# A change to a kernel

A Trainium2 kernel in Tile for eight cores. Each change is traced through the code before it is run; then its result is given, and at the end why.

## The reference

~~~python
import numpy as np
import jax
import jax.numpy as jnp
def _softmax(x, axis=-1):
    return jax.nn.softmax(x, axis=axis)
def _gelu(x):
    return jax.nn.gelu(x, approximate=True)
def _silu(x):
    return jax.nn.silu(x)
def _sigmoid(x):
    return jax.nn.sigmoid(x)
def _layernorm(x, axis=-1, eps=1e-05):
    m = jnp.mean(x, axis=axis, keepdims=True)
    v = jnp.var(x, axis=axis, keepdims=True)
    return (x - m) / jnp.sqrt(v + eps)
def _scatter_add(tgt, idx, src, axis=0):
    return tgt.at[idx].add(src)
def _segment_sum(src, seg, n):
    return jax.ops.segment_sum(src, seg, n)
kernel_name = 'mk_seq_preln_d1_jaxref_r2_fc97ed'
def setup_float32(seed: int=0):
    np.random.seed(seed)
    _w = jnp.asarray
    def _L0_attn_setup():
        import jax, jax.numpy as jnp
        import numpy as np
        EPS = 1e-08
        def unit_projection(x):
            f = jnp.fft.fft(x)
            f = f / (jnp.abs(f) + EPS)
            return jnp.fft.ifft(f).real
        def bind(a, b):
            return jnp.fft.ifft(jnp.fft.fft(a) * jnp.fft.fft(b)).real
        def unbind(s, a):
            return jnp.fft.ifft(jnp.fft.fft(s) * jnp.conj(jnp.fft.fft(a))).real
        key = jax.random.key(0)
        B, S, D = (4, 2048, 512)
        ks = jax.random.split(key, 7)
        scale = 1.0 / np.sqrt(D)
        x = jax.random.normal(ks[0], (B, S, D), dtype=jnp.float32)
        Wq = jax.random.uniform(ks[1], (D, D), jnp.float32, -scale, scale)
        bq = jax.random.uniform(ks[2], (D,), jnp.float32, -scale, scale)
        Wk = jax.random.uniform(ks[3], (D, D), jnp.float32, -scale, scale)
        bk = jax.random.uniform(ks[4], (D,), jnp.float32, -scale, scale)
        Wv = jax.random.uniform(ks[5], (D, D), jnp.float32, -scale, scale)
        bv = jax.random.uniform(ks[6], (D,), jnp.float32, -scale, scale)
        return {'x': x, 'Wq': Wq, 'bq': bq, 'Wk': Wk, 'bk': bk, 'Wv': Wv, 'bv': bv}
    _L0_attn_in = _L0_attn_setup()
    def _L0_ffn_setup():
        import jax, jax.numpy as jnp
        import numpy as np
        DIM = 512
        DEPTH = 7
        PAR = 8
        N_NODES = 2 ** (DEPTH + 1) - 1
        WIDTH = PAR * N_NODES
        key = jax.random.key(0)
        k1, k2, k3, k4 = jax.random.split(key, 4)
        init_k = float(np.sqrt(1.0 / DIM))
        init_k2 = float(np.sqrt(1.0 / ((DEPTH + 1) * PAR)))
        oldx = jax.random.normal(k1, (4, 1024, DIM), dtype=jnp.float32)
        W_in = jax.random.uniform(k2, (WIDTH, DIM), jnp.float32, -init_k, init_k)
        b_in = jax.random.uniform(k3, (WIDTH,), jnp.float32, -init_k, init_k)
        W_out = jax.random.uniform(k4, (DIM, WIDTH), jnp.float32, -init_k2, init_k2)
        return {'oldx': oldx, 'W_in': W_in, 'b_in': b_in, 'W_out': W_out}
    _L0_ffn_in = _L0_ffn_setup()
    _d = {'L0_attn_x': _L0_attn_in['x'], 'L0_attn_Wq': _L0_attn_in['Wq'], 'L0_attn_bq': _L0_attn_in['bq'], 'L0_attn_Wk': _L0_attn_in['Wk'], 'L0_attn_bk': _L0_attn_in['bk'], 'L0_attn_Wv': _L0_attn_in['Wv'], 'L0_attn_bv': _L0_attn_in['bv'], 'L0_ffn_W_in': _L0_ffn_in['W_in'], 'L0_ffn_b_in': _L0_ffn_in['b_in'], 'L0_ffn_W_out': _L0_ffn_in['W_out']}
    _x0 = _d['L0_attn_x']
    _d['L0_attn_x'] = jax.random.normal(jax.random.fold_in(jax.random.key(0), 1), (2, 4096, 512), dtype=_x0.dtype)
    del _x0
    return _d
def reference_float32(L0_attn_x, L0_attn_Wq, L0_attn_bq, L0_attn_Wk, L0_attn_bk, L0_attn_Wv, L0_attn_bv, L0_ffn_W_in, L0_ffn_b_in, L0_ffn_W_out):
    def _L0_attn_ref(x, Wq, bq, Wk, bk, Wv, bv):
        import jax, jax.numpy as jnp
        import numpy as np
        EPS = 1e-08
        def unit_projection(x):
            f = jnp.fft.fft(x)
            f = f / (jnp.abs(f) + EPS)
            return jnp.fft.ifft(f).real
        def bind(a, b):
            return jnp.fft.ifft(jnp.fft.fft(a) * jnp.fft.fft(b)).real
        def unbind(s, a):
            return jnp.fft.ifft(jnp.fft.fft(s) * jnp.conj(jnp.fft.fft(a))).real
        query = unit_projection(jnp.einsum('bsd,ed->bse', x, Wq) + bq)
        keys = unit_projection(jnp.einsum('bsd,ed->bse', x, Wk) + bk)
        values = unit_projection(jnp.einsum('bsd,ed->bse', x, Wv) + bv)
        x_k = bind(keys, values)
        s = jnp.cumsum(x_k, axis=1)
        out = unbind(s, query)
        return out
    def _L0_ffn_ref(oldx, W_in, b_in, W_out):
        import jax, jax.numpy as jnp
        import numpy as np
        DIM = 512
        DEPTH = 7
        PAR = 8
        N_NODES = 2 ** (DEPTH + 1) - 1
        WIDTH = PAR * N_NODES
        x = oldx.reshape(-1, DIM)
        B = x.shape[0]
        logits = x @ W_in.T + b_in
        decisions = (logits > 0).astype(jnp.int32).reshape(B, PAR, N_NODES)
        acts = jax.nn.silu(logits).reshape(B, PAR, N_NODES)
        current = jnp.zeros((B, PAR), dtype=jnp.int32)
        dmap = jax.nn.one_hot(current, N_NODES, dtype=acts.dtype)
        for d in range(DEPTH):
            cur_platform = 2 ** d - 1
            next_platform = 2 ** (d + 1) - 1
            moves = jnp.take_along_axis(decisions, current[..., None], axis=2)[..., 0]
            current = (current - cur_platform) * 2 + moves + next_platform
            dmap = dmap + jax.nn.one_hot(current, N_NODES, dtype=acts.dtype)
        masked = acts * jax.lax.stop_gradient(dmap)
        out = masked.reshape(B, WIDTH) @ W_out.T
        return out.reshape(oldx.shape)
    x = L0_attn_x
    x = x + _L0_attn_ref(_layernorm(x, axis=-1), L0_attn_Wq, L0_attn_bq, L0_attn_Wk, L0_attn_bk, L0_attn_Wv, L0_attn_bv)
    x = x + _L0_ffn_ref(_layernorm(x, axis=-1), L0_ffn_W_in, L0_ffn_b_in, L0_ffn_W_out)
    return x
_drawn_inputs = setup_float32
def setup_float32(seed=0):
    import zlib
    import numpy as np
    out = dict(_drawn_inputs(seed))
    spreads = {}
    factors = {'L0_ffn_b_in': 5.354}
    for name, (base, spread) in spreads.items():
        noise = np.random.default_rng([zlib.crc32(name.encode()), seed]).standard_normal(out[name].shape)
        drawn = base * np.exp(spread * noise) if base else spread * noise
        out[name] = jnp.asarray(drawn.astype(out[name].dtype))
    for name, factor in factors.items():
        out[name] = (out[name] * factor).astype(out[name].dtype)
    return out
def setup_inputs():
    return {k: jnp.asarray(v).astype(jnp.bfloat16) for k, v in setup_float32(0).items()}
def reference(**inputs):
    out = reference_float32(**{k: v.astype(jnp.float32) for k, v in inputs.items()})
    return jax.tree.map(lambda v: v.astype(jnp.bfloat16), out)
~~~

## The kernel

This version passes the check below. Parts that the changes do not touch are left out, as marked.

~~~python
import ml_dtypes
import numpy as np
import concourse.bass as bass
import concourse.tile as tile
from concourse import mybir
from concourse.libnrt import PhysicalAddress
from concourse.replica_groups import get_dma_mask_from_physical, logical_to_physical_core_id
BF = mybir.dt.bfloat16
HF = mybir.dt.float16
F32 = mybir.dt.float32
ALU = mybir.AluOpType
ACTF = mybir.ActivationFunctionType
# ... lines 13 to 15 left out
D = 512
# ... lines 17 to 20 left out
NG = 2
NJ = 4
NT = 8
# ... lines 24 to 71 left out
def _carry_tables():
    m = np.zeros((8, NG, 8, NJ, NT, 128))
    for pid in range(8):
        base = pid - pid % 4
        for g in range(NG):
            for j in range(NJ):
                for gg in range(g + 1):
                    for r in range(base, base + 4):
                        if gg < g or r < pid:
                            m[pid, gg, r, :, g * NJ + j, :] = 1
# ... lines 82 to 138 stand in the diff
    x_d = ins["L0_attn_x"]
    out_d = outs[0]
    fwd, inv = _dft_tables()
    anc_i, anc_l, r_i, r_l = _tree_tables()
    tri = np.triu(np.ones((128, 128)))
    onecol = np.zeros((128, NJ, NJ))
    for j in range(NJ):
        onecol[:, j, j] = 1
    small = np.concatenate([np.eye(128), tri, anc_i, anc_l, onecol.reshape(128, -1)], axis=1)
# ... lines 148 to 152 left out
    c_carry = nc.inline_tensor(_bf(_carry_tables()), name="c_carry")
    from contextlib import ExitStack
    with ExitStack() as st:
# ... lines 156 to 168 stand in the diff
        seq = nc.sync.snap(pid % 4)
        x_sb = [C([128, NJ, D], BF, f"x{g}") for g in range(NG)]
        wraw = {n: wpool.tile([128, 4, D], BF, name=f"wr{n}", tag="wr") for n in "kvq"}
        wfix = {n: wpool.tile([128, 4, D], HF, name=f"wf{n}", tag="wf") for n in "kvq"}
        wcol = {n: C([128, 4], F32, f"wc{n}") for n in "kvq"}
        bcol = {n: C([128, 4, 1], BF, f"bc{n}") for n in "kvq"}
        fw_sb = C([128, 2, D], HF, "fw")
        iv_sb = C([128, 4, D // 2], HF, "iv")
        idh_sb = C([128, 128], HF, "idh")
        sm_sb = C([128, 4 * 128 + NJ * NJ], BF, "sm")
        r_sb = C([128, 2], F32, "r")
# ... lines 180 to 213 left out
        anc_sb = [sm_sb[:, 256:384], sm_sb[:, 384:512]]
        one_sb = sm_sb[:, 512 : 512 + NJ * NJ].rearrange("p (j c) -> p j c", j=NJ)
        eps_ln = C([128, 1], F32, "eps_ln")
        nc.vector.memset(eps_ln[:], LN_EPS)
        eps_u = C([128, 1], F32, "eps_u")
        nc.vector.memset(eps_u[:], EPS)
        tiny = C([128, 1], F32, "tiny")
# ... lines 221 to 228 stand in the diff
        rs1 = [C([128, NJ], F32, f"rs1{g}") for g in range(NG)]
        xnT = [C([128, NJ, 4, 128], HF, f"xnT{g}") for g in range(NG)]
        kv = [C([128, NJ, D], HF, f"kv{g}") for g in range(NG)]
        qn = [C([128, NJ, D], HF, f"qn{g}") for g in range(NG)]
        tot = [C([NJ, D], HF, f"tot{g}") for g in range(NG)]
        tall = C([8 * NT, D], HF, "tall")
        wmine = C([128, 2048], BF, "wmine")
        wall = C([128, 8, 2048], BF, "wall")
        x2 = x_sb
        mv2 = [C([128, NJ, 2], F32, f"mv2{g}") for g in range(NG)]
        rs2 = [C([128, NJ], F32, f"rs2{g}") for g in range(NG)]
        xn2T = [C([128, 4, NJ * 128], BF, f"xn2T{g}") for g in range(NG)]
        msk = [C([128, 16, NJ * 128], BF, "msk0"), None]
        batches = [("", [])]
        sets = {"log": "natural_log_exp_and_others", "silu": "silu_and_others"}
        def after(ins_, other):
            tc.add_manual_dep(
                ins_.ins, other.ins.name,
                mybir.DependencyInfo(mybir.DependencyClass.NoSync, mybir.DependencyReason.DATA),
                reason="activation tables",
            )
        def act(kind, *a, **k):
            if batches[-1][0] != kind:
                load = nc.scalar.preload_act_table_set(sets[kind])
                for other in batches[-1][1]:
                    after(load, other)
                batches.append((kind, [load]))
            ins_ = nc.scalar.activation(*a, **k)
# ... lines 257 to 263 stand in the diff
        def transposes(tp, src):
            for k in range(4):
# ... lines 266 to 272 stand in the diff
                nc.gpsimd.tensor_tensor(wf[:, 2:4, D - 1 : D], bc[:, 0:2, :], bc[:, 2:4, :], ALU.subtract)
            def shift(k):
# ... lines 275 to 288 stand in the diff
                def mms(h=h, box=box):
                    pa = box["pa"] = psb.tile([128, 2, D], F32, name="pbig", tag="pbig")
                    for mm in range(2):
                        m = 2 * h + mm
                        for par in range(2):
                            for k in range(2):
                                nc.tensor.matmul(
                                    pa[:, mm, par * 256 : (par + 1) * 256],
                                    wf[:, 2 * par + k, m * 128 : (m + 1) * 128],
                                    fw_sb[:, k, par * 256 : (par + 1) * 256],
                                    start=(k == 0), stop=(k == 1),
                                )
                def evac(m, box=box):
                    nc.scalar.copy(
# ... lines 303 to 314 stand in the diff
                nc.vector.bn_stats(box["bs"][:], src)
            def ve():
# ... lines 317 to 351 stand in the diff
            def add(eng):
                q = box["sq"]
                eng.tensor_tensor(q[:, :, 1:256], q[:, :, 1:256], q[:, :, 257:512], ALU.add)
# ... lines 355 to 373 stand in the diff
                x = a()[:, im] if i == 1 else a()[:, rr]
                eng.tensor_tensor(box[f"t{i}"][:, 0:255], x, b()[:, im], ALU.mult)
            def first():
                box[key] = dst()
                tt(box[key][:, re], a()[:, re], b()[:, re], ALU.mult)
                tt(box[key][:, im], a()[:, im], b()[:, rr], ALU.mult)
            def second():
                d = box[key]
# ... lines 382 to 393 stand in the diff
                project(g, j, "k", pb[:, 0, :])
                project(g, j, "v", pb[:, 1, :])
            def raw():
                box["raw"] = ework.tile([128, 2, D], BF, name="raw2", tag="raw2")
                nc.scalar.copy(box["raw"][:], box["pb"][:])
# ... lines 399 to 422 stand in the diff
                nc.scalar.copy(box["raw"][:], box["pb"][:])
# ... lines 424 to 442 stand in the diff
                    inc = cc.remote_dma_broadcast_einops(
# ... lines 444 to 459 stand in the diff
                    else:
                        c = k - 4
# ... lines 462 to 468 stand in the diff
                        )
# ... lines 470 to 477 stand in the diff
                    inc = cc.remote_dma_broadcast_einops(
# ... lines 479 to 504 stand in the diff
                        start=(k < 2), stop=(k >= 2),
                    )
            def halves():
                u = box["u"] = ework.tile([128, D], HF, name="u", tag="u")
                eo = box["eo"]
                tt(u[:, 0:256], eo[:, 0:256], eo[:, 256:512], ALU.add)
                tt(u[:, 256:512], eo[:, 0:256], eo[:, 256:512], ALU.subtract)
            def norm():
                box["xn2"] = ework.tile([128, D], BF, name="xn2", tag="xn2")
                nc.vector.tensor_scalar(
# ... lines 515 to 542 stand in the diff
                    box["pb"] = psb.tile([128, 2, D], F32, name="pbig", tag="pbig")
                for k in range(4):
                    o = k * 256 + c * 128
                    nc.tensor.matmul(
                        box["pb"][:, c, :], wall[:, t, o : o + 128], xn2T[g][:, k, :], start=(k == 0), stop=(k == 3)
                    )
            def silu(c):
                if c == 0:
                    box["ac"] = work.tile([128, 2, D], BF, name="ac", tag="ac")
                act("silu", box["ac"][:, c, :], box["pb"][:, c, :], ACTF.Silu, bias=bi_sb[:, c, t : t + 1])
            def decide():
# ... lines 554 to 586 stand in the diff
                        wall[:, c // 2, 1024 + (c % 2) * 512 : 1024 + (c % 2 + 1) * 512],
                        start=(c == 0), stop=(c == 15),
# ... lines 589 to 597 stand in the diff
            pc = g * NJ + j
            if True:
                for arm in tc.SwitchCoreId([POOL, SP], n=128):
# ... lines 601 to 603 left out
                    mask = get_dma_mask_from_physical(arm.pa.phys, root)
                    cc.remote_dma(
                        gath[:, pc, rank, :], y, remote_sem=cc.sems[pc],
                        pid=pa.pnc, routing_id=pa.rid, dma_engine_mask=mask,
                    )
                    if rank == 0:
                        total = 0
                        for r in range(8):
                            src = logical_to_physical_core_id(arm.logical - rank + r, 0)
                            total += get_dma_mask_from_physical(src, root).bit_count()
# ... lines 614 to 632 stand in the diff
                one.fn()
        print("plan", max(a.end for a in att), max(f.end for f in f0), max(o.end for o in o0), [round(a.end, 1) for a in kvs + qs + att])
        early_st.close()
# ... lines 636 to 643 stand in the diff
                    send(0, j, gath, cc)
# ... lines 645 to 652 stand in the diff
~~~

## The check

Each version is built for the chip and then run in the instruction-level simulator with its race detector on. The run must end, and the outputs must be finite and agree with the reference within bounds. A version can fail by a data race, a semaphore race, a deadlock, NaN or inf, wrong values, a read of memory that it has not written, or a refusal by the build. The simulator fills memory that was never written with NaN and refuses most reads of bytes that still belong to an earlier tile. Tile gives a tile its slot at its first write; tiles of one tag take their slots in the order in which the code first writes them, while other ready work may be reordered; a deadlock over slots is found when the kernel is built.

## Change 1, to the kernel above

~~~diff
--- before.py
+++ after.py
@@ -82,57 +82,82 @@
                         elif r == pid:
                             m[pid, gg, r, :j, g * NJ + j, :] = 1
     return m.reshape(8, 8 * NT, NT, 128)
+RANKS = {
+    "fk": 90, "fv": 85, "fq": 30, "ex0": 60, "ex1": 20, "sw": 30, "f0": -100, "o0": -120,
+    **{f"ln{t}": 40 if t < 4 else 20 for t in range(8)},
+    **{f"kv{t}": 40 if t < 4 else 0 for t in range(8)},
+    **{f"q{t}": 30 if t < 4 else 0 for t in range(8)},
+    **{f"at{t}": 30 if t < 4 else 0 for t in range(8)},
+}
 class Step:
-    def __init__(self, eng, cost, fn, deps, take, give, rank, at):
+    def __init__(self, eng, cost, fn, deps, take, give, at, job):
         self.eng, self.cost, self.fn, self.deps = eng, cost, fn, deps
-        self.take, self.give, self.rank, self.at = take, give, rank, at
+        self.take, self.give, self.at, self.job = take, give, at, job
         self.start = self.end = None
 class Plan:
     LAG = 0.12
-    def __init__(self, slots):
+    SLACK = 0.1
+    def __init__(self, slots, ranks):
         self.steps = []
-        self.slots = {k: [0.0] * n for k, n in slots.items()}
-    def add(self, eng, cost, fn, deps=(), take=(), give=(), rank=0.0, at=0.0):
-        one = Step(eng, cost, fn, [d for d in deps if d is not None], take, give, rank, at)
+        self.slots = slots
+        self.ranks = ranks
+        self.job = ""
+    def add(self, eng, cost, fn, deps=(), take=(), give=(), at=0.0):
+        one = Step(eng, cost, fn, [d for d in deps if d is not None], take, give, at, self.job)
         self.steps.append(one)
         return one
     def order(self):
+        slots = {k: [0.0] * n for k, n in self.slots.items()}
         users = {id(one): [] for one in self.steps}
+        waits = {id(one): len(one.deps) for one in self.steps}
         for one in self.steps:
+            one.start = one.end = None
             for d in one.deps:
                 users[id(d)].append(one)
-        tail = {}
+        tail, prio, ready = {}, {}, {}
         for one in reversed(self.steps):
-            tail[id(one)] = one.cost + max([self.LAG + tail[id(u)] for u in users[id(one)]], default=0.0)
-        free = {}
-        left = list(self.steps)
+            i = id(one)
+            tail[i] = one.cost + max([self.LAG + tail[id(u)] for u in users[i]], default=0.0)
+            prio[i] = tail[i] + self.ranks.get(one.job, 0.0)
+            ready[i] = one.at
+        open_ = {}
+        for one in self.steps:
+            if not waits[id(one)]:
+                open_.setdefault(one.eng, []).append(one)
+        free, left = {}, len(self.steps)
         while left:
-            best = None
-            for one in left:
-                if any(d.end is None for d in one.deps):
+            pick = None
+            for eng, ones in open_.items():
+                now = free.get(eng, 0.0)
+                cands = []
+                for one in ones:
+                    t = max(ready[id(one)], now)
+                    for r in one.take:
+                        t = max(t, min(slots[r]) + self.LAG if slots[r] else 1e9)
+                    cands.append((t, -prio[id(one)], one))
+                if not cands:
                     continue
-                if any(not self.slots[r] for r in one.take):
-                    continue
-                ready = max(
-                    [one.at, free.get(one.eng, 0.0)]
-                    + [d.end + (self.LAG if d.eng != one.eng else 0.06) for d in one.deps]
-                    + [min(self.slots[r]) + self.LAG for r in one.take]
-                )
-                key = (round(ready, 2), -(tail[id(one)] + one.rank))
-                slot = best.get(one.eng) if best else None
-                if best is None:
-                    best = {}
-                if slot is None or key < slot[0]:
-                    best[one.eng] = (key, ready, one)
-            _, ready, one = min(best.values(), key=lambda b: b[0])
+                lim = min(c[0] for c in cands) + (self.SLACK if eng != "-" else 0.0)
+                c = min((c for c in cands if c[0] <= lim), key=lambda c: (c[1], c[0]))
+                if pick is None or c[0] < pick[0]:
+                    pick = c
+            t, _, one = pick
+            assert t < 1e8, "no slot"
             for r in one.take:
-                self.slots[r].remove(min(self.slots[r]))
-            one.start, one.end = ready, ready + one.cost
+                slots[r].remove(min(slots[r]))
+            one.start, one.end = t, t + one.cost
             if one.eng != "-":
                 free[one.eng] = one.end
             for r in one.give:
-                self.slots[r].append(one.end)
-            left.remove(one)
+                slots[r].append(one.end)
+            open_[one.eng].remove(one)
+            for u in users[id(one)]:
+                i = id(u)
+                ready[i] = max(ready[i], one.end + (self.LAG if u.eng != one.eng else 0.06))
+                waits[i] -= 1
+                if not waits[i]:
+                    open_.setdefault(u.eng, []).append(u)
+            left -= 1
         return sorted(self.steps, key=lambda one: (one.start, one.end))
 def kernel(tc, ins, outs):
     nc = tc.nc
@@ -156,13 +181,15 @@
         const = st.enter_context(tc.tile_pool(name="const", bufs=1))
         work = st.enter_context(tc.tile_pool(name="work", bufs=2))
         psb = st.enter_context(tc.tile_pool(name="psb", bufs=2, space=bass.MemoryType.PSUM))
-        ps1 = st.enter_context(tc.tile_pool(name="ps1", bufs=1, space=bass.MemoryType.PSUM))
+        ps1 = st.enter_context(tc.tile_pool(name="ps1", bufs=4, space=bass.MemoryType.PSUM))
+        def bank(shape, dt):
+            return ps1.tile(shape, dt, name="bank", tag="bank")
         early_st = ExitStack()
         early = early_st.enter_context(tc.tile_pool(name="early", bufs=1))
         ework = early_st.enter_context(tc.tile_pool(name="ework", bufs=3))
         wpool = early_st.enter_context(tc.tile_pool(name="wpool", bufs=2))
         EARLY = {"win", "wout", "fw", "iv", "wmine"} | {p + n for p in ("wr", "wf", "A") for n in "kvq"}
-        EARLY |= {"xn0", "xn1", "xn2"} | {p + str(g) for p in ("xnT", "kv", "qn") for g in range(NG)}
+        EARLY |= {"xn0", "xn1", "xn2", "xn3"} | {p + str(g) for p in ("xnT", "kv", "qn") for g in range(NG)}
         def C(shape, dt, name):
             return (early if name in EARLY else const).tile(shape, dt, name=name, tag=name)
         pid = nc.sync.partition_id()
@@ -221,8 +248,8 @@
         nc.vector.memset(tiny[:], TINY)
         expo = C([128, NJ], F32, "expo")
         nc.gpsimd.memset(expo[:], -0.5)
-        xns = [C([128, D], HF, f"xn{i}") for i in range(3)]
-        for i in range(3):
+        xns = [C([128, D], HF, f"xn{i}") for i in range(4)]
+        for i in range(4):
             nc.gpsimd.memset(xns[i][:, D - 1 : D], 1.0)
         A = {n: C([128, 4, D], HF, f"A{n}") for n in "kvq"}
         mv1 = [C([128, NJ, 2], F32, f"mv1{g}") for g in range(NG)]
@@ -257,7 +284,7 @@
             after(ins_, batches[-1][1][0])
             batches[-1][1].append(ins_)
             return ins_
-        plan = Plan({"pbig": 2, "pout": 2, "tp": 1, "pc": 1, "kv": 3, "q": 2, "att": 3, "xn0": 1, "xn1": 1, "xn2": 1, "ac": 2, "wr": 2})
+        plan = Plan({"pbig": 2, "bank": 4, "kv": 3, "q": 2, "att": 3, "xn": 4, "ac": 2}, RANKS)
         P, S, V, G, N = "PE", "ACT", "DVE", "POOL", "-"
         tt = nc.vector.tensor_tensor
         re, im, rr = slice(0, NF), slice(NF, D), slice(1, 256)
@@ -266,7 +293,7 @@
                 nc.tensor.transpose(
                     tp[:, k, :], src[:, k * 128 : (k + 1) * 128], idh_sb[:] if src.dtype == HF else ident
                 )
-        def fold(n, at, rank):
+        def fold(n, at):
             w, wf, bc = wraw[n], wfix[n], bcol[n]
             def edge():
                 nc.gpsimd.tensor_tensor(wf[:, 0:2, D - 1 : D], bc[:, 0:2, :], bc[:, 2:4, :], ALU.add)
@@ -275,14 +302,14 @@
                 nc.vector.tensor_scalar(
                     wf[:, k, 0 : D - 1], wf[:, k, 0 : D - 1], wcol[n][:, k : k + 1], None, ALU.subtract
                 )
-            a = plan.add(V, 0.6, lambda: tt(wf[:, 0:2, :], w[:, 0:2, :], w[:, 2:4, :], ALU.add), rank=rank, at=at)
+            a = plan.add(V, 0.6, lambda: tt(wf[:, 0:2, :], w[:, 0:2, :], w[:, 2:4, :], ALU.add), at=at)
             a = plan.add(
-                V, 0.6, lambda: tt(wf[:, 2:4, :], w[:, 0:2, :], w[:, 2:4, :], ALU.subtract), [a], rank=rank, at=at
-            )
-            a = plan.add(V, 0.07, lambda: nc.vector.tensor_copy(wcol[n][:], wf[:, :, D - 1]), [a], rank=rank)
-            b = plan.add(G, 0.3, edge, [a], rank=rank)
+                V, 0.6, lambda: tt(wf[:, 2:4, :], w[:, 0:2, :], w[:, 2:4, :], ALU.subtract), [a], at=at
+            )
+            a = plan.add(V, 0.07, lambda: nc.vector.tensor_copy(wcol[n][:], wf[:, :, D - 1]), [a])
+            b = plan.add(G, 0.3, edge, [a])
             for k in range(4):
-                a = plan.add(V, 0.26, lambda k=k: shift(k), [a], rank=rank)
+                a = plan.add(V, 0.26, lambda k=k: shift(k), [a])
             done = []
             for h in range(2):
                 box = {}
@@ -303,12 +330,12 @@
                         A[n][:, m, :].rearrange("p (r q c) -> p q r c", r=2, q=2),
                         box["pa"][:, m % 2, :].rearrange("p (q r c) -> p q r c", q=2, r=2),
                     )
-                c = plan.add(P, 1.6, mms, [a, b], ["pbig"], rank=rank)
-                c = plan.add(S, 0.48, lambda m=2 * h, evac=evac: evac(m), [c], rank=rank)
-                c = plan.add(S, 0.48, lambda m=2 * h + 1, evac=evac: evac(m), [c], give=["pbig"], rank=rank)
+                c = plan.add(P, 1.6, mms, [a, b], ["pbig"])
+                c = plan.add(S, 0.48, lambda m=2 * h, evac=evac: evac(m), [c])
+                c = plan.add(S, 0.48, lambda m=2 * h + 1, evac=evac: evac(m), [c], give=["pbig"])
                 done.append(c)
             return done
-        def stats(src, mv, rs, j, deps, rank, at=0.0):
+        def stats(src, mv, rs, j, deps, at=0.0):
             box = {}
             def bn():
                 box["bs"] = work.tile([128, 6], F32, name="bs", tag="bs", bufs=8)
@@ -317,35 +344,35 @@
                 nc.vector.bn_aggr(mv[:, j, :], box["bs"][:])
                 box["ve"] = work.tile([128, 1], F32, name="ve", tag="ve", bufs=8)
                 nc.vector.tensor_scalar(box["ve"][:], mv[:, j, 1:2], LN_EPS, None, ALU.add)
-            a = plan.add(V, 0.6, bn, deps, rank=rank, at=at)
-            a = plan.add(V, 0.2, ve, [a], rank=rank)
+            a = plan.add(V, 0.6, bn, deps, at=at)
+            a = plan.add(V, 0.2, ve, [a])
             return plan.add(
                 G, 0.4, lambda: nc.gpsimd.tensor_tensor(rs[:, j : j + 1], box["ve"][:], expo[:, 0:1], ALU.pow),
-                [a], rank=rank,
-            )
-        def ln1(g, j, at, rank):
-            a = stats(x_sb[g][:, j, :], mv1[g], rs1[g], j, [], rank, at)
+                [a],
+            )
+        def ln1(g, j, at):
+            a = stats(x_sb[g][:, j, :], mv1[g], rs1[g], j, [], at)
             box = {}
             def norm():
-                xn = xns[j % 3]
+                xn = box["xn"] = xns[(g * NJ + j) % 4]
                 nc.vector.tensor_scalar(
                     xn[:, 0 : D - 1], x_sb[g][:, j, 0 : D - 1], mv1[g][:, j, 0:1], rs1[g][:, j : j + 1],
                     ALU.subtract, ALU.mult,
                 )
             def flip():
-                box["tp"] = ps1.tile([128, 4, 128], HF, name="tp", tag="tp")
-                transposes(box["tp"], xns[j % 3])
-            a = plan.add(V, 0.35, norm, [a], [f"xn{j % 3}"], rank=rank)
-            a = plan.add(P, 0.35, flip, [a], ["tp"], [f"xn{j % 3}"], rank=rank)
+                box["bank"] = bank([128, 4, 128], HF)
+                transposes(box["bank"], xns[j % 3])
+            a = plan.add(V, 0.35, norm, [a], ["xn"])
+            a = plan.add(P, 0.35, flip, [a], ["bank"], ["xn"])
             if j % 2:
-                return plan.add(S, 0.48, lambda: nc.scalar.copy(xnT[g][:, j], box["tp"][:]), [a], (), ["tp"], rank=rank)
+                return plan.add(S, 0.48, lambda: nc.scalar.copy(xnT[g][:, j], box["bank"][:]), [a], (), ["bank"])
             return plan.add(
-                V, 0.33, lambda: nc.vector.tensor_copy(xnT[g][:, j], box["tp"][:]), [a], (), ["tp"], rank=rank
+                V, 0.33, lambda: nc.vector.tensor_copy(xnT[g][:, j], box["bank"][:]), [a], (), ["bank"]
             )
         def project(g, j, n, dst):
             for k in range(4):
                 nc.tensor.matmul(dst, xnT[g][:, j, k, :], A[n][:, k, :], start=(k == 0), stop=(k == 3))
-        def magnitudes(box, n, a, rank):
+        def magnitudes(box, n, a):
             def sq():
                 box["sq"] = ework.tile([128, n, D], BF, name=f"sq{n}", tag=f"sq{n}")
                 tt(box["sq"][:], box["raw"][:], box["raw"][:], ALU.mult)
@@ -355,19 +382,19 @@
             def ln():
                 box["v"] = ework.tile([128, n, 258], F32, name=f"amp{n}", tag=f"amp{n}")[:, :, 0:NF]
                 act("log", box["v"], box["sq"][:, :, 0:NF], ACTF.Ln, bias=tiny[:])
-            a = plan.add(V, 0.6 if n == 2 else 0.34, sq, [a], rank=rank)
+            a = plan.add(V, 0.6 if n == 2 else 0.34, sq, [a])
             if n == 2:
-                a = plan.add(V, 0.34, lambda: add(nc.vector), [a], rank=rank)
+                a = plan.add(V, 0.34, lambda: add(nc.vector), [a])
             else:
-                a = plan.add(G, 0.6, lambda: add(nc.gpsimd), [a], rank=rank)
+                a = plan.add(G, 0.6, lambda: add(nc.gpsimd), [a])
             c = 0.62 if n == 2 else 0.31
-            a = plan.add(S, c, ln, [a], rank=rank)
-            a = plan.add(S, c - 0.05, lambda: act("log", box["v"], box["v"], ACTF.Exp, scale=0.5), [a], rank=rank)
-            return plan.add(S, c, lambda: act("log", box["v"], box["v"], ACTF.Ln, bias=eps_u[:]), [a], rank=rank)
+            a = plan.add(S, c, ln, [a])
+            a = plan.add(S, c - 0.05, lambda: act("log", box["v"], box["v"], ACTF.Exp, scale=0.5), [a])
+            return plan.add(S, c, lambda: act("log", box["v"], box["v"], ACTF.Ln, bias=eps_u[:]), [a])
         def rescale(dst, src, r):
             tt(dst[:, 0:NF], src[:, 0:NF], r[:, 0:NF], ALU.mult)
             tt(dst[:, NF:D], src[:, NF:D], r[:, 1:256], ALU.mult)
-        def cplx(box, dst, a, b, conj, dt, key, deps, rank, pool):
+        def cplx(box, dst, a, b, conj, dt, key, deps, pool):
             def t(i):
                 box[f"t{i}"] = ework.tile([128, 256], dt, name=f"t{i}{key}", tag=f"t{i}{key}")
                 eng = nc.gpsimd if pool[i - 1] else nc.vector
@@ -382,12 +409,12 @@
                 tt(d[:, rr], d[:, rr], box["t1"][:, 0:255], ALU.add if conj else ALU.subtract)
                 tt(d[:, im], d[:, im], box["t2"][:, 0:255], ALU.subtract if conj else ALU.add)
             m = [
-                plan.add(G if pool[i] else V, 0.65 if pool[i] else 0.2, lambda i=i: t(i + 1), deps, rank=rank)
+                plan.add(G if pool[i] else V, 0.65 if pool[i] else 0.2, lambda i=i: t(i + 1), deps)
                 for i in range(2)
             ]
-            m.append(plan.add(V, 0.4, first, deps, rank=rank))
-            return plan.add(V, 0.4, second, m, rank=rank)
-        def keys_values(g, j, deps, rank):
+            m.append(plan.add(V, 0.4, first, deps))
+            return plan.add(V, 0.4, second, m)
+        def keys_values(g, j, deps):
             box = {}
             def mms():
                 pb = box["pb"] = psb.tile([128, 2, D], F32, name="pbig", tag="pbig")
@@ -399,24 +426,24 @@
             def rec():
                 box["r"] = ework.tile([128, 258], BF, name="rec2", tag="rec2")
                 act("log", box["r"][:, 0:NF], box["v"][:, 0], ACTF.Exp, scale=-1.0)
-            a = plan.add(P, 2.2, mms, deps, ["kv", "pbig"], rank=rank)
-            raw_ = plan.add(S, 0.9, raw, [a], (), ["pbig"], rank=rank)
-            a = magnitudes(box, 2, raw_, rank)
+            a = plan.add(P, 2.2, mms, deps, ["kv", "pbig"])
+            raw_ = plan.add(S, 0.9, raw, [a], (), ["pbig"])
+            a = magnitudes(box, 2, raw_)
             a = plan.add(
                 G, 0.7,
                 lambda: nc.gpsimd.tensor_tensor(box["v"][:, 0], box["v"][:, 0], box["v"][:, 1], ALU.add),
-                [a], rank=rank,
-            )
-            a = plan.add(S, 0.31, rec, [a], rank=rank)
+                [a],
+            )
+            a = plan.add(S, 0.31, rec, [a])
             b = cplx(
                 box, lambda: ework.tile([128, D], BF, name="prod", tag="prod"), lambda: box["raw"][:, 0],
-                lambda: box["raw"][:, 1], False, BF, "k", [raw_], rank, (True, True),
-            )
-            return plan.add(V, 0.4, lambda: rescale(kv[g][:, j], box["k"], box["r"]), [a, b], (), ["kv"], rank=rank)
-        def queries(g, j, deps, rank):
+                lambda: box["raw"][:, 1], False, BF, "k", [raw_], (True, True),
+            )
+            return plan.add(V, 0.4, lambda: rescale(kv[g][:, j], box["k"], box["r"]), [a, b], (), ["kv"])
+        def queries(g, j, deps):
             box = {}
             def mms():
-                box["pb"] = psb.tile([128, 1, D], F32, name="pout", tag="pout")
+                box["pb"] = bank([128, 1, D], F32)
                 project(g, j, "q", box["pb"][:, 0])
             def raw():
                 box["raw"] = ework.tile([128, 1, D], BF, name="raw1", tag="raw1", bufs=2)
@@ -424,19 +451,19 @@
             def rec():
                 box["r"] = ework.tile([128, 258], BF, name="rec1", tag="rec1", bufs=2)
                 act("log", box["r"][:, 0:NF], box["v"][:, 0], ACTF.Exp, scale=-1.0)
-            a = plan.add(P, 1.1, mms, deps, ["q", "pout"], rank=rank)
-            a = plan.add(S, 0.48, raw, [a], (), ["pout"], rank=rank)
-            a = magnitudes(box, 1, a, rank)
-            a = plan.add(S, 0.28, rec, [a], rank=rank)
+            a = plan.add(P, 1.1, mms, deps, ["q", "bank"])
+            a = plan.add(S, 0.48, raw, [a], (), ["bank"])
+            a = magnitudes(box, 1, a)
+            a = plan.add(S, 0.28, rec, [a])
             return plan.add(
-                V, 0.4, lambda: rescale(qn[g][:, j], box["raw"][:, 0], box["r"]), [a], (), ["q"], rank=rank
-            )
-        def exchange(g, deps, rank):
+                V, 0.4, lambda: rescale(qn[g][:, j], box["raw"][:, 0], box["r"]), [a], (), ["q"]
+            )
+        def exchange(g, deps):
             box = {}
             dst = tall[32 * g : 32 * (g + 1), :]
             def mms(j):
                 if j == 0:
-                    box["pt"] = psb.tile([NJ, D], F32, name="pout", tag="pout")
+                    box["pt"] = bank([NJ, D], F32)
                 nc.tensor.matmul(box["pt"][:], one_sb[:, j, :], kv[g][:, j, :], start=(j == 0), stop=(j == NJ - 1))
             def send():
                 with tc.collective(replica_groups=GROUP, shared_outs=[dst], sems=1) as cc:
@@ -444,16 +471,16 @@
                         dst, tot[g][:], remote_sem=cc.sems[0], repeat="R p c -> S (R p) c"
                     )
                     cc.wait_inc(cc.sems[0], inc, acquire=[dst])
-            a = plan.add(P, 1.1, lambda: [mms(j) for j in range(NJ)], deps, ["pout"], rank=rank)
-            a = plan.add(V, 0.6, lambda: nc.vector.tensor_copy(tot[g][:], box["pt"][:]), [a], (), ["pout"], rank=rank)
-            a = plan.add(N, 0.5, send, [a], rank=rank)
-            return plan.add(N, 4.0, lambda: None, [a], rank=rank)
-        def share_weights(at, deps, rank):
+            a = plan.add(P, 1.1, lambda: [mms(j) for j in range(NJ)], deps, ["bank"])
+            a = plan.add(V, 0.6, lambda: nc.vector.tensor_copy(tot[g][:], box["pt"][:]), [a], (), ["bank"])
+            a = plan.add(N, 0.5, send, [a])
+            return plan.add(N, 4.0, lambda: None, [a])
+        def share_weights(at, deps):
             prev, done = list(deps), []
             for k in range(6):
                 box = {}
                 def flip(k=k, box=box):
-                    tp = box["tp"] = ps1.tile([128, 4, 128], BF, name="tp", tag="tp")
+                    tp = box["bank"] = bank([128, 4, 128], BF)
                     if k < 4:
                         for c in range(2):
                             nc.tensor.transpose(tp[:, c, :], win_sb[:, c, k * 128 : (k + 1) * 128], ident)
@@ -462,7 +489,7 @@
                         for i in range(4):
                             nc.tensor.transpose(tp[:, i, :], wout_sb[:, i, c * 127 : c * 127 + 128], ident)
                 def evac(k=k, box=box):
-                    tp = box["tp"]
+                    tp = box["bank"]
                     if k < 4:
                         nc.vector.tensor_copy(
                             wmine[:, k * 256 : (k + 1) * 256], tp[:, 0:2, :].rearrange("p c n -> p (c n)")
@@ -470,8 +497,8 @@
                     else:
                         o = 1024 + (k - 4) * 512
                         nc.vector.tensor_copy(wmine[:, o : o + 512], tp[:].rearrange("p k e -> p (k e)"))
-                a = plan.add(P, 0.2 if k < 4 else 0.35, flip, prev, ["tp"], rank=rank, at=at)
-                a = plan.add(V, 0.2 if k < 4 else 0.33, evac, [a], (), ["tp"], rank=rank)
+                a = plan.add(P, 0.2 if k < 4 else 0.35, flip, prev, ["bank"], at=at)
+                a = plan.add(V, 0.2 if k < 4 else 0.33, evac, [a], (), ["bank"])
                 done.append(a)
             def send():
                 with tc.collective(replica_groups=GROUP, shared_outs=[wall[:]], sems=1) as cc:
@@ -479,26 +506,26 @@
                         wall[:], wmine[:], remote_sem=cc.sems[0], repeat="R p c -> S p R c"
                     )
                     cc.wait_inc(cc.sems[0], inc, acquire=[wall[:]])
-            a = plan.add(N, 0.5, send, done, rank=rank)
-            return plan.add(N, 14.0, lambda: None, [a], rank=rank)
-        def attend(g, j, deps, rank):
+            a = plan.add(N, 0.5, send, done)
+            return plan.add(N, 14.0, lambda: None, [a])
+        def attend(g, j, deps):
             box = {}
             n = 32 * (g + 1)
             def tri():
-                po = box["po"] = psb.tile([128, D], F32, name="pout", tag="pout")
+                po = box["po"] = bank([128, D], F32)
                 nc.tensor.matmul(po[:], tri_sb, kv[g][:, j, :], start=True, stop=False)
                 nc.tensor.matmul(po[:], carry_sb[0:n, g * NJ + j, :], tall[0:n, :], start=False, stop=True)
             def copy(dst, src, eng=nc.scalar.copy):
                 box[dst] = ework.tile([128, D], HF, name=dst, tag=dst)
                 nc.scalar.copy(box[dst][:], box[src][:])
             def flip():
-                box["tp"] = ps1.tile([128, 4, 128], HF, name="tp", tag="tp")
-                transposes(box["tp"], box["a"])
+                box["bank"] = bank([128, 4, 128], HF)
+                transposes(box["bank"], box["a"])
             def flipped():
                 box["pT"] = ework.tile([128, 4, 128], HF, name="pT", tag="pT")
-                nc.scalar.copy(box["pT"][:], box["tp"][:])
+                nc.scalar.copy(box["pT"][:], box["bank"][:])
             def ifft():
-                po = box["po"] = psb.tile([128, D], F32, name="pout", tag="pout")
+                po = box["po"] = bank([128, D], F32)
                 for k in (0, 2, 1, 3):
                     nc.tensor.matmul(
                         po[:, (k % 2) * 256 : (k % 2 + 1) * 256], box["pT"][:, k, :], iv_sb[:, k, :],
@@ -515,28 +542,28 @@
                     box["xn2"][:], x2[g][:, j, :], mv2[g][:, j, 0:1], rs2[g][:, j : j + 1], ALU.subtract, ALU.mult
                 )
             def flip2():
-                box["tp"] = ps1.tile([128, 4, 128], BF, name="tp", tag="tp")
-                transposes(box["tp"], box["xn2"])
-            a = plan.add(P, 0.55, tri, deps, ["att", "pout"], rank=rank)
-            a = plan.add(S, 0.48, lambda: copy("s", "po"), [a], (), ["pout"], rank=rank)
+                box["bank"] = bank([128, 4, 128], BF)
+                transposes(box["bank"], box["xn2"])
+            a = plan.add(P, 0.55, tri, deps, ["att", "bank"])
+            a = plan.add(S, 0.48, lambda: copy("s", "po"), [a], (), ["bank"])
             a = cplx(
                 box, lambda: ework.tile([128, D], HF, name="p", tag="p"), lambda: box["s"],
-                lambda: qn[g][:, j], True, HF, "a", [a], rank, (False, False),
-            )
-            a = plan.add(P, 0.35, flip, [a], ["tp"], rank=rank)
-            a = plan.add(S, 0.48, flipped, [a], (), ["tp"], rank=rank)
-            a = plan.add(P, 0.6, ifft, [a], ["pout"], rank=rank)
-            a = plan.add(S, 0.48, lambda: copy("eo", "po"), [a], (), ["pout"], rank=rank)
-            a = plan.add(V, 0.4, halves, [a], rank=rank)
-            a = plan.add(V, 0.33, lambda: tt(x2[g][:, j, :], box["u"][:], x_sb[g][:, j, :], ALU.add), [a], rank=rank)
-            a = stats(x2[g][:, j, :], mv2[g], rs2[g], j, [a], rank)
-            a = plan.add(V, 0.33, norm, [a], rank=rank)
-            a = plan.add(P, 0.35, flip2, [a], ["tp"], ["att"], rank=rank)
+                lambda: qn[g][:, j], True, HF, "a", [a], (False, False),
+            )
+            a = plan.add(P, 0.35, flip, [a], ["bank"])
+            a = plan.add(S, 0.48, flipped, [a], (), ["bank"])
+            a = plan.add(P, 0.6, ifft, [a], ["bank"])
+            a = plan.add(S, 0.48, lambda: copy("eo", "po"), [a], (), ["bank"])
+            a = plan.add(V, 0.4, halves, [a])
+            a = plan.add(V, 0.33, lambda: tt(x2[g][:, j, :], box["u"][:], x_sb[g][:, j, :], ALU.add), [a])
+            a = stats(x2[g][:, j, :], mv2[g], rs2[g], j, [a])
+            a = plan.add(V, 0.33, norm, [a])
+            a = plan.add(P, 0.35, flip2, [a], ["bank"], ["att"])
             return plan.add(
-                S, 0.48, lambda: nc.scalar.copy(xn2T[g][:, :, j * 128 : (j + 1) * 128], box["tp"][:]),
-                [a], (), ["tp"], rank=rank,
-            )
-        def ffn_in(g, t, deps, tables, rank):
+                S, 0.48, lambda: nc.scalar.copy(xn2T[g][:, :, j * 128 : (j + 1) * 128], box["bank"][:]),
+                [a], (), ["bank"],
+            )
+        def ffn_in(g, t, deps, tables):
             box = {}
             def mms(c):
                 if c == 0:
@@ -554,33 +581,29 @@
                 box["dec"] = work.tile([128, D], BF, name="dec", tag="dec")
                 nc.vector.tensor_scalar(box["dec"][:], box["ac"][:, 0, :], 0.0, None, ALU.is_gt)
             def count(c):
-                if g:
-                    tag = "tp" if c else "pc"
-                else:
-                    tag = "pc"
-                box["pc"] = ps1.tile([128, D], F32, name="pc", tag=tag)
-                nc.tensor.matmul(box["pc"][:], anc_sb[c], box["dec"][:], start=True, stop=True)
+                box["bank"] = bank([128, D], F32)
+                nc.tensor.matmul(box["bank"][:], anc_sb[c], box["dec"][:], start=True, stop=True)
             def mask(c):
                 nc.vector.scalar_tensor_tensor(
-                    msk[g][:, 2 * t + c, :], box["pc"][:], r_sb[:, c : c + 1], box["ac"][:, c, :],
+                    msk[g][:, 2 * t + c, :], box["bank"][:], r_sb[:, c : c + 1], box["ac"][:, c, :],
                     ALU.is_equal, ALU.mult,
                 )
             add = plan.add
-            m0 = add(P, 1.06, lambda: mms(0), deps, ["pbig", "ac"], rank=rank)
-            s0 = add(S, 0.57, lambda: silu(0), [m0] + tables, rank=rank)
-            m1 = add(P, 1.06, lambda: mms(1), [m0], rank=rank)
-            s1 = add(S, 0.57, lambda: silu(1), [m1, s0], (), ["pbig"], rank=rank)
-            d = add(V, 0.2, decide, [s0], rank=rank)
-            a = add(P, 0.27, lambda: count(0), [d], ["pc"], rank=rank)
-            a = add(V, 0.67, lambda: mask(0), [a], (), ["pc"], rank=rank)
-            a = add(P, 0.27, lambda: count(1), [d, a], ["pc"], rank=rank)
-            return add(V, 0.67, lambda: mask(1), [a, s1], (), ["pc", "ac"], rank=rank)
+            m0 = add(P, 1.06, lambda: mms(0), deps, ["pbig", "ac"])
+            s0 = add(S, 0.57, lambda: silu(0), [m0] + tables)
+            m1 = add(P, 1.06, lambda: mms(1), [m0])
+            s1 = add(S, 0.57, lambda: silu(1), [m1, s0], (), ["pbig"])
+            d = add(V, 0.2, decide, [s0])
+            a = add(P, 0.27, lambda: count(0), [d], ["bank"])
+            a = add(V, 0.67, lambda: mask(0), [a], (), ["bank"])
+            a = add(P, 0.27, lambda: count(1), [d, a], ["bank"])
+            return add(V, 0.67, lambda: mask(1), [a, s1], (), ["bank", "ac"])
         out_v = out_d[:, :, :].rearrange("b (g c j p) e -> g j p b c e", g=NG, c=4, j=NJ, p=128)
-        def ffn_out(g, j, deps, rank):
+        def ffn_out(g, j, deps):
             box = {}
             def mms(h):
                 if h == 0:
-                    box["po"] = psb.tile([128, D], F32, name="pout", tag="pout")
+                    box["po"] = bank([128, D], F32)
                 for c in range(4 * h, 4 * h + 4):
                     nc.tensor.matmul(
                         box["po"][:], msk[g][:, c, j * 128 : (j + 1) * 128],
@@ -589,9 +612,9 @@
                     )
             a = None
             for h in range(4):
-                a = plan.add(P, 1.06, lambda h=h: mms(h), [a] + (deps if h == 0 else []), ["pout"] if h == 0 else [], rank=rank)
+                a = plan.add(P, 1.06, lambda h=h: mms(h), [a] + (deps if h == 0 else []), ["bank"] if h == 0 else [])
             return plan.add(
-                V, 0.6, lambda: tt(x2[g][:, j, :], box["po"][:], x2[g][:, j, :], ALU.add), [a], (), ["pout"], rank=rank
+                V, 0.6, lambda: tt(x2[g][:, j, :], box["po"][:], x2[g][:, j, :], ALU.add), [a], (), ["bank"]
             )
         def send(g, j, gath, cc):
             y = x2[g][:, j, :]
@@ -614,19 +637,26 @@
                         cc.wait_inc(cc.sems[pc], total, acquire=[gath[:, pc, :, :]])
                         for b in range(2):
                             nc.sync.dma_start(out_v[g, j, :, b], gath[:, pc, 4 * b : 4 * b + 4, :])
-        fk = fold("k", 4.6, 90)
-        lns = [ln1(t // NJ, t % NJ, (7.1, 7.1, 8.0, 8.0, 9.6, 9.6, 10.4, 10.4)[t], 40 if t < NJ else 20) for t in range(NT)]
-        fv = fold("v", 6.5, 85)
-        kvs = [keys_values(t // NJ, t % NJ, [lns[t]] + fk + fv, 40 if t < NJ else 0) for t in range(NT)]
-        ex0 = exchange(0, kvs[0:NJ], 60)
-        fq = fold("q", 14.0, 30)
-        wts = share_weights(16.5, [ex0.deps[0]], 30)
-        qs = [queries(t // NJ, t % NJ, [lns[t]] + fq, 30 if t < NJ else 0) for t in range(NT)]
-        ex1 = exchange(1, kvs[NJ:] + [wts.deps[0]], 20)
-        att = [attend(t // NJ, t % NJ, [(ex0, ex1)[t // NJ], qs[t]] + kvs[t : t + 1], 30 if t < NJ else 0) for t in range(NT)]
+        ats = (7.1, 7.1, 8.0, 8.0, 9.6, 9.6, 10.4, 10.4)
+        def job(name, fn, *a):
+            plan.job = name
+            return fn(*a)
+        fk = job("fk", fold, "k", 4.6)
+        lns = [job(f"ln{t}", ln1, t // NJ, t % NJ, ats[t]) for t in range(NT)]
+        fv = job("fv", fold, "v", 6.5)
+        kvs = [job(f"kv{t}", keys_values, t // NJ, t % NJ, [lns[t]] + fk + fv) for t in range(NT)]
+        ex0 = job("ex0", exchange, 0, kvs[0:NJ])
+        fq = job("fq", fold, "q", 14.0)
+        wts = job("sw", share_weights, 16.5, [ex0.deps[0]])
+        qs = [job(f"q{t}", queries, t // NJ, t % NJ, [lns[t]] + fq) for t in range(NT)]
+        ex1 = job("ex1", exchange, 1, kvs[NJ:] + [wts.deps[0]])
+        att = [
+            job(f"at{t}", attend, t // NJ, t % NJ, [(ex0, ex1)[t // NJ], qs[t], kvs[t]]) for t in range(NT)
+        ]
+        plan.job = "tables"
         tables = plan.add(S, 1.28, lambda: None, qs + kvs)
-        f0 = [ffn_in(0, t, att[0:NJ] + [wts], [tables], -100) for t in range(8)]
-        o0 = [ffn_out(0, j, f0, -120) for j in range(NJ)]
+        f0 = [job("f0", ffn_in, 0, t, att[0:NJ] + [wts], [tables]) for t in range(8)]
+        o0 = [job("o0", ffn_out, 0, j, f0) for j in range(NJ)]
         order = plan.order()
         with tc.manual_schedule(engines={mybir.EngineType.PE, mybir.EngineType.Activation, mybir.EngineType.DVE, mybir.EngineType.Pool}):
             for one in order:
@@ -636,8 +666,8 @@
         with tc.tile_pool(name="late", bufs=1, reuse_waits="tile") as late:
             msk[1] = late.tile([128, 16, NJ * 128], BF, name="msk1", tag="msk1")
             gath = late.tile([128, NG * NJ, 8, D], BF, name="gath", tag="gath")
-            plan = Plan({"pbig": 2, "pout": 2, "pc": 2, "ac": 2})
-            f1 = [ffn_in(1, t, [], [], 0) for t in range(8)]
+            plan = Plan({"pbig": 2, "bank": 4, "ac": 2}, RANKS)
+            f1 = [ffn_in(1, t, [], []) for t in range(8)]
             order = plan.order()
             with tc.collective(replica_groups=GROUP, shared_outs=[gath[:]], sems=NG * NJ) as cc:
                 for j in range(NJ):
@@ -645,8 +675,8 @@
                 for one in order:
                     one.fn()
                 for j in range(NJ):
-                    plan = Plan({"pout": 2})
-                    ffn_out(1, j, [], 0)
+                    plan = Plan({"bank": 4}, RANKS)
+                    ffn_out(1, j, [])
                     for one in plan.order():
                         one.fn()
                     send(1, j, gath, cc)
~~~

### Trace

1. Diff, hunk by hunk.
 - `RANKS`, `Step`, `Plan`: ranks go by job name. `order()` keeps a ready list per engine, a 0.1 slack and a copy of the slots.
 - Pools: `ps1` goes from bufs=1 to bufs=4 with one tag `bank`. Tags `pout`, `tp` and `pc` disappear. `xn3` joins EARLY.
 - `xns` has four tiles and the memset loop runs to 4. Plan slots become `bank` 4 and `xn` 4.
 - `fold`, `stats`, `magnitudes`, `cplx`: only the rank argument goes.
 - `ln1`: the `norm` index becomes `(g * NJ + j) % 4`; `flip` uses `bank` and `xns[j % 3]`.
 - `queries`, `exchange`, `share_weights`, `attend`, `ffn_in`, `ffn_out`: tiles move to `bank`.
 - Driver: `job(...)` wrappers, and new slot tables for the late plans.

2. PSUM space. `pbig` is [128, 2, 512] fp32, which is 4096 bytes or two banks; with 2 bufs that is 4 banks. `bank` tiles reach at most 512 fp32, one bank each; 4 bufs make 4. The total is 8 of the 8 banks per partition that the Trainium skill gives in its PSUM page. The old count was 4 + 2 (`pout`) + 1 (`tp`) + 1 (`pc`) = 8. This closes.

3. Can `order()` stall or emit a user before its producer? `waits` counts the deps, and a step enters `open_` only at zero. `ready[i]` is raised to the producer's end plus 0.06 or 0.12, so a consumer starts later and sorts later. `slots` is copied per call and `take` removes the earliest free time. Bank holders such as `tri`, `flip`, `ifft` and `count` each release in their evacuation, whose other deps do not wait for a second bank, apart from `mask(1)`. That one also needs `s1`, a matmul and an activation already holding `pbig`, so it needs no bank either. No cycle appears.

4. Names. `box["bank"]` in `ffn_in` is rewritten by `count(1)`, which depends on `mask(0)` through `[d, a]`. In `attend`, `flip2` rewrites it long after `flipped` read it. `ffn_out` passes `[a]` with `a` None on the first trip, and `add` filters it. Late plans have job "" and `self.ranks.get(one.job, 0.0)` handles it. `share_weights` returns a step whose `deps[0]` is the send, so `wts.deps[0]` still orders `ex1`. These close.

5. `ln1`. The write is `xn = box["xn"] = xns[(g * NJ + j) % 4]`; with NJ = 4 the index is j for both groups. The read is `transposes(box["bank"], xns[j % 3])`.
 - j=0: writes xns[0], reads xns[0].
 - j=1: writes 1, reads 1.
 - j=2: writes 2, reads 2.
 - j=3: writes xns[3], reads xns[3 % 3] = xns[0].
 Does anything else read xns[3]? `box["xn"]` is stored, but `flip` does not use it, and no printed line reads it. So the normalised rows of t=3 and t=7 never reach `xnT[g][:, 3]`; those places get whatever xns[0] holds.

6. What does xns[0] hold when `flip` of t=3 is emitted? Only column 511 comes from the memset, so an early read would meet unwritten bytes. The planner is run by hand on DVE.
 - `fk` occupies DVE from 4.6 to about 7.27. `fv` (base 85 against 40) then wins every choice, because each next step is ready within the 0.1 slack; it ends near 9.94.
 - All of ln0 to ln3 are then ready. Odd j ends with a 0.48 ACT copy and even j with a 0.33 DVE copy, so odd tiles have a tail longer by 0.15 and go first: bn of 1, 3, 0, 2 runs from 9.94 to 12.34.
 - `ve` in the order 1, 3, 0, 2 runs from 12.34 to 13.14. The POOL pow steps run at 12.66, 13.06 and 13.46, each 0.4 long.
 - norm1 starts at 13.18, norm3 at 13.58, and norm0 at 13.98 (pow0 ends at 13.86, plus 0.12).

7. The same on PE. The two fold-k blocks run about 7.39 to 10.59, and the fold-v blocks about 10.59 to 13.79. flip1 then takes 13.79 to 14.14, and flip3, ready at 14.05, starts at about 14.14. norm0 starts at 13.98, so the sorted list emits norm0 before flip3. The margin is about 0.16, and omitted lines do not add planned steps among these. Thus flip3 reads written bytes, those of tile 0, and Tile's tracked read-after-write dependency orders the access. An unwritten read stays possible only if this estimate is off.

8. Is there a race in that cross read? xns tiles are ordinary Tile tiles and each access is tracked, so norm0, flip3 and a later norm4 on xns[0] get waits. The four `xn` slots are only planner counters: a norm of group 1 may take a slot freed by another index. That can affect which tile xns[0] holds when it is read, but it does not leave accesses unordered.

9. Group 1 behaves alike. flip of t=7 reads xns[0], holding tile 4's rows or still tile 0's; neither is tile 7.

10. Size of the effect. `project` feeds `xnT[g][:, 3]` to keys, values and queries. So 128 tokens in each group of 512 on a core take another block's projections. The wrong key-value products enter `exchange` and the prefix sums of later tokens, and the wrong queries unbind in the rows of t=3 and t=7. Each unit-projected query is then unrelated to the right one, while the summed state grows with the token count, so the attention term is of the order of x or above. The outputs remain finite, since the transposed rows are normalised data.

11. Remaining places. `xn3` adds 512 halfs, 1 KiB per partition; the SBUF total cannot be formed from the printed lines. The matmul operands keep their dtypes, and the transposes write fp16 or bf16 tiles matching their inputs.

12. Weighing. The index mismatch `% 4` against `% 3` is met on every schedule for j=3, and it substitutes another tile's rows. By the hand schedule the bytes are already written and ordered, so the forecast is finite but wrong values. A read of unwritten xns[0] ranks second, since norm0 precedes flip3 only narrowly. The PSUM budget and slot logic give no earlier failure.

Verdict before the run: it gives wrong values (chance of passing: 2 in 100).

### Result

The version gave wrong values.

~~~text
AssertionError: relative error 8.157839e-01 > 2e-2
assert 0.815783863041843 < 0.02
~~~

## Trying a fix

Step 5 of the trace found this fault: `norm` writes `xns[(g * NJ + j) % 4]` while `flip` still reads `xns[j % 3]`, so tiles 3 and 7 transpose another tile's rows. The relative error 8.157839e-01 against the bound 2e-2, with finite outputs, matches it.

~~~diff
--- before.py
+++ after.py
@@ -362,5 +362,5 @@
             def flip():
                 box["bank"] = bank([128, 4, 128], HF)
-                transposes(box["bank"], xns[j % 3])
+                transposes(box["bank"], box["xn"])
             a = plan.add(V, 0.35, norm, [a], ["xn"])
             a = plan.add(P, 0.35, flip, [a], ["bank"], ["xn"])
~~~

`flip` now reads the very tile that `norm` of the same step wrote, for every j in both groups. The risk is the pooled `xn` counter: norm of tile 4 may be emitted before flip of tile 0, since a slot freed by another index satisfies it, and would then overwrite `xns[0]` before it is read. Near-regular order within each group and the later group's lower rank make that unlikely. PSUM stays at 8 banks. Chance of passing: 77 in 100.

The patched version passed the check.

The pass confirms that reading `box["xn"]` cures the fault; the patched version was not run on a chip. It keeps the four tiles and the pooled slots and gives up nothing. The pooled `"xn": 4` counter still lets the plan issue a `norm` on an index whose earlier tile awaits its `flip`; one slot name per index would close that. The pass shows only that no harmful order arose in this plan.

## Why change 1 failed

The rule comes from the code: a reader must use the tile that its writer filled. Tile orders accesses to the tile that the code names, so it cannot notice that the wrong one is named.

Before the change, `norm` and `flip` both used index `j % 3`, and one planner slot for each of `xn0` to `xn2` kept a later `norm` behind the earlier `flip` of the same tile.

A chip would compute the same wrong values, since the indices are fixed when the program is built.

The trace in hindsight. The step that decided it is 5, which runs j = 0 to 3 and finds the write to `xns[3]` and the read of `xns[0]`.

Steps 6 and 7 rest on a hand schedule with the 0.1 slack and a margin of about 0.16. The result agrees with them that no unwritten read was met first, but does not confirm the times. Step 8 saw that the four `xn` slots are only planner counters. Tracked accesses leave no race, but follow the order in which the plan issues them, so that order still has to be right; the patched version keeps these counters and passed. Step 11 left the SBUF total open; the patched version keeps `xn3`, so the space suffices. Step 10 put the attention term at the order of x or above, and the size of the error is in keeping with that.

To carry over. When a change enlarges a ring of hand-indexed buffers, compare the index in the writer, in the reader and in the planner's slot names, and run it for the first j at which the old and new moduli differ.
